# A change to a kernel

A Trainium2 kernel in raw Bass. Each change is traced through the code before it is run; then its result is given, and at the end why.

## The inputs

The reference program's inputs, by name, type and shape:

~~~text
x: float32 [32, 128, 128]
itok_B_34_63: int32 [32]
fside_Bx16xSxS_0: float32 [32, 16, 128, 128]
itok_B_6_14: int32 [32]
mask_Bx1xSxS_bk0: bool [32, 1, 128, 128]
L0_cond_W_ada: float32 [128, 256]
L0_cond_b_ada: float32 [256]
L0_cond_Wq: float32 [128, 128]
L0_cond_bq: float32 [128]
L0_cond_Wk: float32 [128, 128]
L0_cond_bk: float32 [128]
L0_cond_Wv: float32 [128, 128]
L0_cond_bv: float32 [128]
L0_cond_Wo: float32 [128, 128]
L0_cond_bo: float32 [128]
L0_cond_W1: float32 [128, 512]
L0_cond_b1: float32 [512]
L0_cond_W2: float32 [512, 128]
L0_cond_b2: float32 [128]
L0_cond_g2: float32 [128]
L0_cond_beta2: float32 [128]
L1_cond_ln_g: float32 [128]
L1_cond_ln_b: float32 [128]
L1_cond_subj_emb: float32 [32, 64]
L1_cond_hyp_w1: float32 [64, 128]
L1_cond_hyp_b1: float32 [128]
L1_cond_hyp_w2: float32 [128, 128]
L1_cond_hyp_b2: float32 [128]
L1_cond_sty_w1: float32 [128, 64]
L1_cond_sty_b1: float32 [64]
L1_cond_sty_w2: float32 [64, 256]
L1_cond_sty_b2: float32 [256]
L1_cond_router_w: float32 [128, 8]
L1_cond_exp_w1: float32 [8, 128, 512]
L1_cond_exp_b1: float32 [8, 512]
L1_cond_exp_w2: float32 [8, 512, 128]
L1_cond_exp_b2: float32 [8, 128]
~~~

## The kernel

This version passes the check below. Parts that the changes do not touch are left out, as marked.

~~~python
from contextlib import ExitStack
import numpy as np
import concourse.bass as bass
from concourse import mybir
ALU = mybir.AluOpType
ACT = mybir.ActivationFunctionType
AX = mybir.AxisListType
F32 = mybir.dt.float32
BF16 = mybir.dt.bfloat16
I32 = mybir.dt.int32
U32 = mybir.dt.uint32
U8 = mybir.dt.uint8
P = 128
NB = 32
H, HD = 16, 8
FF = 512
NCH = FF // P
E = 8
TOPK = 2
SLOTS = 8
Q_PART = [0, 0, 0, 1, 1, 1, 2, 2]
K_PART = [0, 1, 2, 0, 1, 2, 0, 1]
BK = 64 + NCH
VC = HD + 1
VW = 8 * VC
MASKED = -3.0e38
W_WIDTH = [2 * P, P, P, P, P, P, 64, 8]
W_AT = [sum(W_WIDTH[:k]) for k in range(len(W_WIDTH))]
W_COLS = sum(W_WIDTH)
ROW = 138
DEST, GATE = 136, 137
TOKENS = NB * P
REGION = TOKENS + P
MAX_TILES = TOPK * TOKENS // P + E - 1
TILES = -(-MAX_TILES // 4) * 4
NOWHERE = 4 * TOPK * TOKENS
EPS, EPS_T = 1e-5, 1e-8
# ... lines 38 to 40 left out
N_COLS = 15
class At:
    def __init__(self, unit, i, c, count):
        self.unit, self.i, self.c, self.count = unit, i, c, count
    @property
    def v(self):
        return self.i * self.unit + self.c
    def ring(self, r):
        return self.c % r
    def turn(self, r):
        return self.i * (self.unit // r) + self.c // r
    def __bool__(self):
        return not isinstance(self.i, int) or 0 <= self.v < self.count
STEP = 4
class Slot:
    def __init__(self, i, b):
        self.i, self.b, self.odd = i, b, b % 2 == 1
    def tile(self, lag):
        return At(STEP, self.i, self.b - lag, TILES)
    def batch(self, lag):
        return At(STEP, self.i, self.b - lag, NB)
    def pair(self, ahead):
        return At(STEP // 2, self.i, (self.b + ahead) // 2, NB // 2)
def batch_at(k):
    return At(STEP, 0, k, NB)
def pair_at(k):
    return At(STEP // 2, 0, k, NB // 2)
def tile_at(k):
    return At(STEP, 0, k, TILES)
def wait(eng, sem, value):
    if not isinstance(value, int) or value > 0:
        eng.wait_ge(sem, value)
def wait_first(eng, *options):
    for exists, sem, value in options:
        if exists:
            wait(eng, sem, value)
            return
def settle(eng, n):
    if not isinstance(n.i, int):
        eng.nop(nofuse=True)
FIRST_SLOT, LAST_SLOT = -4, NB + 5
def all_slots(eng, slot, after=None):
    for s in range(FIRST_SLOT, 2 * STEP):
        slot(Slot(0, s))
        if after and s in after:
            after[s]()
    with eng.Fori(2, NB // STEP - 2) as i:
        for b in range(STEP):
            slot(Slot(i, b))
    for s in range(NB - 2 * STEP, LAST_SLOT + 1):
        slot(Slot(0, s))
def all_tiles(eng, slot):
    for s in range(2 * STEP):
        slot(Slot(0, s))
    with eng.Fori(2, TILES // STEP) as i:
        for b in range(STEP):
            slot(Slot(i, b))
    for s in range(TILES, TILES + 4):
        slot(Slot(0, s))
def build(nc, a, out, phases=3):
    ctx = ExitStack()
    with ctx:
        def sb(name, shape, dt=F32):
            return ctx.enter_context(nc.sbuf_tensor(name, shape, dt))
        def sem(name):
            return ctx.enter_context(nc.semaphore(name))
        part_scr = nc.dram_tensor("part_scr", (2, 6, P, 2 * P), BF16, kind="Internal").ap()
        rows_scr = nc.dram_tensor("rows_scr", (E * REGION, ROW), F32, kind="Internal").ap()
        y_scr = nc.dram_tensor("y_scr", (TOPK * TOKENS + P, P), F32, kind="Internal").ap()
        ident = sb("ident", [P, P])
        ident_b = sb("ident_b", [P, P], BF16)
        before = sb("before", [P, P], BF16)
# ... lines 113 to 118 left out
        w_ada, w_q, w_k, w_v, w_o, hyp_w2, sty_w1, w_r = (
            w_sq[:, at:at + n] for at, n in zip(W_AT, W_WIDTH))
        w_1 = sb("w_1", [P, FF])
        w_2 = sb("w_2", [P, NCH, P])
        cols = sb("cols", [P, N_COLS])
# ... lines 124 to 128 left out
        rows_bc = sb("rows_bc", [P, 3, P])
        bv_bc, bo_bc, b2_bc = (rows_bc[:, k] for k in range(3))
        ints = sb("ints", [P, 2, NB], I32)
        subj = sb("subj", [NB, 64])
        w_64 = sb("w_64", [64, 3 * P])
        hyp_w1, sty_w2 = w_64[:, 0:P], w_64[:, P:3 * P]
        pre = sb("pre", [P, 12, NB])
        scale1 = sb("scale1", [P, NB])
        shift = sb("shift", [P, NB])
# ... lines 138 to 156 left out
        x_in = sb("x_in", [P, 2, 2, P])
        mask_u8 = sb("mask_u8", [P, 2, 2, P], U8)
        mask_b = sb("mask_b", [P, 2, 2, P], BF16)
        x_n = sb("x_n", [P, 2, P])
# ... lines 161 to 185 left out
        mv_f = sb("mv_f", [P, 2, 2, 2])
        mv_2, mv_3, mv_t = (sb(n, [P, 2, 2]) for n in ("mv_2", "mv_3", "mv_t"))
        rs_f = sb("rs_f", [P, 2, 2])
# ... lines 189 to 201 left out
        def res(n):
            return resid[:, bass.ds(n.v, 1), :].rearrange("p o d -> p (o d)")
        def bank(name):
            return ctx.enter_context(nc.psum_tensor(name, [P, 512], F32))
        s_ps = [bank("s_ps0"), bank("s_ps1")]
        t_ps = [bank("t_ps0"), bank("t_ps1")]
        c_ps = bank("c_ps")
        m0, m1, m2 = bank("m0"), bank("m1"), bank("m2")
        w_loaded, c_loaded, e_loaded = sem("w_loaded"), sem("c_loaded"), sem("e_loaded")
        const_ready = sem("const_ready")
        dve_const = sem("dve_const")
        pre_dve, pre_act, pre_pe, style_dve = sem("pre_dve"), sem("pre_act"), sem("pre_pe"), sem("style_dve")
# ... lines 214 to 217 left out
        stack_loaded = [sem(f"stack_loaded{r}") for r in range(2)]
        (p_xt, p_xb, p_qk, p_v, p_s, p_t, p_pv, p_den, p_ct, p_wo, p_n2, p_up, p_dn, p_zt, p_rr, p_pos) = (
            sem(n) for n in ("p_xt", "p_xb", "p_qk", "p_v", "p_s", "p_t", "p_pv", "p_den", "p_ct", "p_wo", "p_n2",
                             "p_up", "p_dn", "p_zt", "p_rr", "p_pos"))
        (a_xt, a_qk, a_exp, a_c, a_ct, a_h2, a_tanh, a_ht, a_rr, a_gate, a_hf, a_mask,
         a_part) = (
            sem(n) for n in ("a_xt", "a_qk", "a_exp", "a_c", "a_ct", "a_h2", "a_tanh", "a_ht", "a_rr", "a_gate", "a_hf",
                             "a_mask", "a_part"))
        (v_statf, v_xn, v_xb, v_v, v_part, v_s, v_ctx, v_x2, v_n2, v_u, v_gelu, v_x3, v_z, v_statt,
         v_hf, v_route, v_pos) = (
            sem(n) for n in ("v_statf", "v_xn", "v_xb", "v_v", "v_part", "v_s", "v_ctx", "v_x2", "v_n2",
                             "v_u", "v_gelu", "v_x3", "v_z", "v_statt", "v_hf", "v_route", "v_pos"))
        v_gates = sem("v_gates")
        v_mv, v_posc, v_hf3, v_rt = sem("v_mv"), sem("v_posc"), sem("v_hf3"), sem("v_rt")
        (g_rf, g_r2, g_r3, g_rt, g_sub, g_b2) = (sem(n) for n in ("g_rf", "g_r2", "g_r3", "g_rt", "g_sub", "g_b2"))
        g_rows = [sem(f"g_rows{r}") for r in range(4)]
        z_rows, z_rows_sp, z_rows_act, t_tab, mp_tab = sem("z_rows"), sem("z_rows_sp"), sem("z_rows_act"), sem("t_tab"), sem("mp_tab")
        b1_ready = sem("b1_ready")
        B1_STEPS = 14
        CONSTS = 27
        PADS_POOL, PADS_SP = 1, 4
        TAB_STEPS = 15
        rows_loaded = [sem(f"rows_loaded{r}") for r in range(4)]
        (mp_t, mp_up, mp_dn, ma_ht, ma_relu, ma_y, mv_meta, mv_w, mv_y) = (
            sem(n) for n in ("mp_t", "mp_up", "mp_dn", "ma_ht", "ma_relu", "ma_y", "mv_meta", "mv_w", "mv_y"))
        y_out = [sem(f"y_out{r}") for r in range(4)]
        y_loaded = [sem(f"y_loaded{r}") for r in range(4)]
        summed, stored = sem("summed"), sem("stored")
        N_C, N_E, N_W = 3, 3 + E, 8
        PART = P * 2 * P
        w_now = [score[:, r].rearrange("p h t -> p (h t)")[:, 0:EXPERT] for r in range(4)]
        block = ctx.enter_context(nc.Block())
        @block.sync
        def _(sp):
            def load(dst, src, sem_):
                sp.dma_start(dst, src).then_inc(sem_, 16)
            load(ints[:], a["ints"].rearrange("(o k) b -> o k b", o=1).broadcast_to((P, 2, NB)), c_loaded)
            load(cols[:], a["cols"], c_loaded)
            load(x_in[:, 0], a["x"][0:2].rearrange("b t d -> t b d"), x_loaded[0])
            load(w_sq[:], a["w_sq"], c_loaded)
            load(x_in[:, 1], a["x"][2:4].rearrange("b t d -> t b d"), x_loaded[1])
            load(rows_bc[:], a["rows"].rearrange("(o k) d -> o k d", o=1).broadcast_to((P, 3, P)), w_loaded)
            load(subj[:], a["subj_emb"], w_loaded)
# ... lines 261 to 265 left out
            def load_x(j):
                wait(sp, v_xn, 2 * (j.v - 1))
                settle(sp, j)
                sp.dma_start(x_in[:, j.ring(2)], a["x"][bass.ds(j.v * 2, 2)].rearrange("b t d -> t b d")).then_inc(
                    x_loaded[j.ring(2)], 16)
            def load_mask(j):
                wait(sp, a_mask, j.v - 1)
                settle(sp, j)
                sp.dma_start(mask_u8[:, j.ring(2)], a["mask"][bass.ds(j.v * 2, 2)].rearrange("b q k -> q b k")).then_inc(
                    mask_loaded[j.ring(2)], 16)
            def load_bias(n):
                wait(sp, p_t, 4 * (n.v - 3))
                settle(sp, n)
                for h0 in (0, 8):
                    sp.dma_start(score[:, n.ring(4), h0:h0 + 8],
                                 a["bias"][bass.ds(n.v, 1), h0:h0 + 8].rearrange("o h q k -> q (o h) k")).then_inc(
                        bias_loaded[n.ring(4)], 16)
            def store_parts(j):
                if not isinstance(j.v, int) or j.v >= 2:
                    sp.wait_ge(stack_loaded[j.ring(2)], 16 * 12 * (j.turn(2)))
                settle(sp, j)
                sp.wait_ge(v_part, 4 * (j.v + 1))
                settle(sp, j)
                for half in range(2):
                    sp.dma_start(part_scr[j.ring(2), 3 * half:3 * half + 3].rearrange("a p t -> p a t"),
                                 qk_p[:, :, half, :]).then_inc(parts_stored, 16)
# ... lines 292 to 310 left out
            def load_experts():
                sp.dma_start(w_e[:, :, X_W1:X_W2], a["exp_w1"].rearrange("e p n -> p e n")).then_inc(e_loaded, 16)
                for e in range(E):
                    sp.dma_start(w_e[:, e, X_W2:X_B1].rearrange("p (c n) -> p c n", c=NCH),
                                 a["exp_w2"][e].rearrange("(c p) n -> p c n", p=P)).then_inc(e_loaded, 16)
                sp.dma_start(w_e[:, :, X_B1:X_B2], a["exp_b1"]).then_inc(e_loaded, 16)
                sp.dma_start(w_e[:, :, X_B2:EXPERT],
                             a["exp_b2"].rearrange("(o e) n -> o e n", o=1).broadcast_to((P, E, P))).then_inc(e_loaded, 16)
            def slot(s):
                if isinstance(s.i, int) and s.b == 2:
                    load_experts()
# ... lines 322 to 339 left out
            for r in range(4):
                sp.wait_ge(g_rows[r], 32 * NB // 4)
            sp.wait_ge(z_rows, 16 * PADS_POOL)
            sp.wait_ge(z_rows_sp, 16 * (E - PADS_SP))
            sp.wait_ge(z_rows_act, 16 * (PADS_SP - PADS_POOL))
            sp.wait_ge(t_tab, TAB_STEPS)
            def load_rows(n):
                wait(sp, mp_t, n.v - 3)
                settle(sp, n)
                wait(sp, mv_meta, n.v - 3)
                settle(sp, n)
                first = sp.value_load(tab[0:1, 1, bass.ds(n.v, 1)], min_val=0, max_val=E * REGION - P)
                sp.dma_start(rows_in[:, n.ring(4)], rows_scr[bass.ds(first, P), :]).then_inc(rows_loaded[n.ring(4)], 16)
            load_rows(tile_at(0))
            load_rows(tile_at(1))
            def tile_slot(s):
                if s.tile(-2):
                    load_rows(s.tile(-2))
# ... lines 358 to 371 left out
        def _(pool):
            def step(ins, n):
                ins.then_inc(const_ready, 1)
                pool.wait_ge(const_ready, n)
# ... lines 376 to 396 left out
            def sub(n, half):
                pool.wait_ge(v_s, 4 * n.v + 2 * half + 2)
                h0 = 8 * half
                sl = score[:, n.ring(4), h0:h0 + 8, :]
                nc.gpsimd.tensor_tensor(sl, sl, top[:, n.ring(2), h0:h0 + 8].unsqueeze(2).broadcast_to((P, 8, P)),
                                        ALU.subtract).then_inc(g_sub, 1)
            def scatter(n):
                pool.wait_ge(v_gates, 2 * n.v + 2)
                pool.wait_ge(v_pos, 2 * n.v + 2)
                settle(pool, n)
                for k in range(TOPK):
                    nc.gpsimd.indirect_dma_start(
                        rows_scr[:, :], bass.IndirectOffsetOnAxis(ap=slot_i[:, n.ring(4), k:k + 1], axis=0),
                        row[:, n.ring(4), k, :], None).then_inc(g_rows[n.ring(4)], 16)
            def slot(s):
                if s.batch(1):
                    sub(s.batch(1), 1)
# ... lines 414 to 436 left out
                if not s.odd and s.pair(6):
                    j = s.pair(6)
                    pool.wait_ge(v_statf, 4 * j.v + 4)
                    nc.gpsimd.tensor_tensor(rs_f[:, j.ring(2)], mv_f[:, j.ring(2), :, 1], m_half[:, 0:2],
                                            ALU.pow).then_inc(g_rf, 1)
            for c in (0, ):
                j = pair_at(c)
                pool.wait_ge(v_statf, 4 * j.v + 4)
                nc.gpsimd.tensor_tensor(rs_f[:, j.ring(2)], mv_f[:, j.ring(2), :, 1], m_half[:, 0:2],
                                        ALU.pow).then_inc(g_rf, 1)
            for hh in range(2):
                for r in range(2):
# ... lines 449 to 460 left out
            def tile_slot(s):
                n = s.tile(3)
                if n:
                    pool.wait_ge(ma_y, n.v + 1)
                    settle(pool, n)
                    nc.gpsimd.indirect_dma_start(
                        y_scr[:, :], bass.IndirectOffsetOnAxis(ap=dest_i[:, n.ring(4):n.ring(4) + 1], axis=0),
                        y_g[:, n.ring(4)], None, bounds_check=TOPK * TOKENS - 1,
                        oob_is_err=False).then_inc(y_out[n.ring(4)], 16)
            all_tiles(pool, tile_slot)
        @block.scalar
        def _(act):
            def once(ins):
                ins.then_inc(pre_act, 1)
            act.wait_ge(pre_dve, 9)
            once(nc.scalar.activation(pre[:, 5], pre[:, 4], ACT.Sin))
            act.wait_ge(pre_act, 1)
            once(nc.scalar.activation(pre[:, 6], pre[:, 5], ACT.Silu))
            act.wait_ge(pre_pe, 2)
            once(nc.scalar.activation(shift[:], m1[:, 0:NB], ACT.Identity, bias=cols[:, C_BADA_H:C_BADA_H + 1]))
            def style_1():
                act.wait_ge(pre_pe, 4)
                once(nc.scalar.activation(pre[:, 7], t_ps[0][:, 0:NB], ACT.Relu, bias=cols[:, C_HB1:C_HB1 + 1]))
            def style_2():
                act.wait_ge(pre_pe, 5)
                once(nc.scalar.activation(pre[:, 8], t_ps[1][:, 0:NB], ACT.Identity, bias=cols[:, C_HB2:C_HB2 + 1]))
            def style_3():
                act.wait_ge(pre_pe, 6)
                once(nc.scalar.activation(pre[0:64, 9], c_ps[0:64, 0:NB], ACT.Relu, bias=cols[0:64, C_SB1:C_SB1 + 1]))
            def style_4():
                act.wait_ge(pre_pe, 8)
                once(nc.scalar.activation(beta[:], t_ps[1][:, 0:NB], ACT.Identity, bias=cols[:, C_SB2B:C_SB2B + 1]))
            def style_5():
                act.wait_ge(style_dve, 4)
                once(nc.scalar.activation(pre[:, 10], pre[:, 1], ACT.Exp))
                act.wait_ge(pre_act, 8)
                once(nc.scalar.activation(pre[:, 11], pre[:, 10], ACT.Ln, bias=1.0))
            def exps(n, c):
                act.wait_ge(p_t, 4 * n.v + c + 1)
                wait(act, p_pv, 4 * n.v + c - 1)
                nc.scalar.activation(prob[:, c % 2], t_ps[c % 2][:, :], ACT.Exp).then_inc(a_exp, 1)
            def slot(s):
                n = s.batch(2)
                if n:
                    act.wait_ge(p_pv, 4 * n.v + 4)
                    wait(act, p_den, n.v)
                    nc.scalar.activation(ctx_u[:, :], c_ps[0:VW, 0:2 * P], ACT.Copy).then_inc(a_c, 1)
                n = s.batch(6)
                if n:
                    act.wait_ge(p_rr, n.v + 1)
                    wait(act, g_rows[n.ring(4)], 32 * n.turn(4))
                    nc.scalar.activation(row[:, n.ring(4), :, 0:P + E],
                                         m0[:, 0:P + E].unsqueeze(1).broadcast_to((P, TOPK, P + E)),
                                         ACT.Copy).then_inc(a_rr, 1)
                p = s.batch(1)
                if p:
                    exps(p, 0)
                if not s.odd and s.pair(4):
                    j = s.pair(4)
                    act.wait_ge(p_xt, j.v + 1)
                    wait(act, p_v, j.v - 1)
                    act.wait_ge(pre_act, 3)
                    act.wait_ge(pre_dve, 10)
                    for b in range(2):
                        nc.scalar.activation(x_t[:, j.ring(2), b * P:(b + 1) * P], m0[:, b * P:(b + 1) * P],
                                             ACT.Identity, bias=shift[:, bass.ds(j.v * 2 + b, 1)],
                                             scale=scale1[:, bass.ds(j.v * 2 + b, 1)]).then_inc(a_xt, 1)
                if s.odd and s.pair(3):
                    j = s.pair(3)
                    act.wait_ge(p_qk, j.v + 1)
                    act.wait_ge(pre_dve, 11)
                    wait(act, v_part, 4 * j.v)
                    nc.scalar.activation(qk_f[:, 0:2 * P], m0[:, 0:2 * P], ACT.Identity,
                                         bias=cols[:, C_BQ:C_BQ + 1], scale=float(HD) ** -0.5).then_inc(a_qk, 1)
                    nc.scalar.activation(qk_f[:, 2 * P:4 * P], m0[:, 2 * P:4 * P], ACT.Identity,
                                         bias=cols[:, C_BK:C_BK + 1]).then_inc(a_qk, 1)
                    act.wait_ge(a_qk, 2 * j.v + 2)
                    wait(act, parts_stored, 32 * j.v)
                    nc.scalar.activation(qk_p[:, 0].rearrange("p a t -> p (a t)"), qk_f[:], ACT.Copy).then_inc(a_part, 1)
                n = s.batch(3)
                if n:
                    act.wait_ge(p_n2, n.v + 1)
                    wait(act, p_up, n.v)
                    nc.scalar.activation(h_2[:], m2[:, 0:P], ACT.Identity, bias=cols[:, C_BETA2:C_BETA2 + 1],
                                         scale=cols[:, C_G2:C_G2 + 1]).then_inc(a_h2, 1)
                if p:
                    exps(p, 1)
                n = s.batch(2)
                if n:
                    act.wait_ge(p_ct, n.v + 1)
                    wait(act, p_wo, n.v)
                    nc.scalar.activation(ctx_t[:], m1[:, 0:P], ACT.Copy).then_inc(a_ct, 1)
                n = s.batch(3)
                if n:
# ... lines 555 to 572 left out
                if n:
                    act.wait_ge(p_zt, n.v + 1)
                    nc.scalar.activation(h_t[:, n.ring(2)], m0[:, 0:P], ACT.Identity, bias=cols[:, C_LNB:C_LNB + 1],
                                         scale=cols[:, C_LNG:C_LNG + 1]).then_inc(a_ht, 1)
                if s.odd and s.pair(1):
                    j = s.pair(1)
# ... lines 579 to 590 left out
            def tile_slot(s):
                n = s.tile(0)
                if n:
                    act.wait_ge(mp_t, n.v + 1)
                    wait(act, mp_up, n.v - 1)
                    nc.scalar.activation(h_mt[:, n.ring(2)], t_ps[n.ring(2)][:, 0:P], ACT.Copy).then_inc(ma_ht, 1)
                n = s.tile(1)
                if n:
# ... lines 599 to 604 left out
                n = s.tile(2)
# ... lines 606 to 612 left out
        def _(dve):
            seen = [0]
            def once(ins):
                ins.then_inc(pre_dve, 1)
                seen[0] += 1
                dve.wait_ge(pre_dve, seen[0])
            def stats_f(j, between=()):
                r = j.ring(2)
                dve.wait_ge(x_loaded[r], 16 * (j.turn(2) + 1))
                settle(dve, j)
                for b in range(2):
                    nc.vector.bn_stats(stat_f[:, b], x_in[:, r, b]).then_inc(v_statf, 1)
                dve.wait_ge(v_statf, 4 * j.v + 2)
                settle(dve, j)
                for b in range(2):
                    nc.vector.bn_aggr(mv_f[:, r, b], stat_f[:, b]).then_inc(v_mv, 1)
                while between:
                    between.pop(0)()
                dve.wait_ge(v_mv, 2 * j.v + 2)
                wait(dve, g_rf, j.v - 1)
                nc.vector.tensor_scalar(mv_f[:, r, :, 1], mv_f[:, r, :, 1], EPS, None, ALU.add).then_inc(v_statf, 2)
            stats_f(pair_at(0))
            dve.wait_ge(c_loaded, 16 * N_C)
            dve.wait_ge(const_ready, 10)
            once(nc.vector.tensor_copy(pre[:, 0], ints[:, 0]))
            once(nc.vector.tensor_scalar(pre[:, 0], pre[:, 0], 0.01, 4000.0, ALU.mult, ALU.mult))
            once(nc.vector.tensor_scalar(pre[:, 1], pre[:, 0], cols[:, C_FREQ:C_FREQ + 1], None, ALU.mult))
            two_pi = 2 * np.pi
            c1 = 6.28125
            c2 = float(np.float32(np.floor((two_pi - c1) * 2 ** 20) / 2 ** 20))
            c3 = float(np.float32(two_pi - c1 - c2))
            magic = 1.5 * 2 ** 23
            once(nc.vector.tensor_scalar(pre[:, 2], pre[:, 1], 1.0 / two_pi, cols[:, C_PHASE:C_PHASE + 1],
                                         ALU.mult, ALU.add))
            once(nc.vector.tensor_scalar(pre[:, 2], pre[:, 2], magic, magic, ALU.add, ALU.subtract))
            once(nc.vector.scalar_tensor_tensor(pre[:, 3], pre[:, 2], -c1, pre[:, 1], ALU.mult, ALU.add))
            once(nc.vector.scalar_tensor_tensor(pre[:, 4], pre[:, 2], -c2, pre[:, 3], ALU.mult, ALU.add))
            once(nc.vector.scalar_tensor_tensor(pre[:, 3], pre[:, 2], -c3, pre[:, 4], ALU.mult, ALU.add))
            dve.wait_ge(pre_dve, 8)
            nc.vector.tensor_scalar(pre[:, 2], cols[:, C_PHASE:C_PHASE + 1].broadcast_to((P, NB)), two_pi, None,
                                    ALU.mult).then_inc(dve_const, 1)
            dve.wait_ge(dve_const, 1)
            nc.vector.tensor_tensor(pre[:, 4], pre[:, 3], pre[:, 2], ALU.add).then_inc(dve_const, 1)
            dve.wait_ge(dve_const, 2)
            once(nc.vector.tensor_scalar(pre[:, 4], pre[:, 4], float(np.float32(3.1415925)),
                                         -float(np.float32(3.1415925)), ALU.min, ALU.max))
            dve.wait_ge(pre_pe, 1)
            once(nc.vector.tensor_scalar(scale1[:], m0[:, 0:NB], cols[:, C_BADA_S:C_BADA_S + 1], 1.0,
                                         ALU.add, ALU.add))
            once(nc.vector.tensor_scalar(cols[:, C_BQ:C_BQ + 1], cols[:, C_BQ:C_BQ + 1], float(HD) ** -0.5, None,
                                         ALU.mult))
            once(nc.vector.tensor_scalar(pre[0:NB, 2], ints[0:NB, 1], iota_p[0:NB, 0:1], None, ALU.is_equal))
            styled = [0]
            def style(ins):
                styled[0] += 1
                ins.then_inc(style_dve, 1)
                dve.wait_ge(style_dve, styled[0])
            def style_0():
                dve.wait_ge(pre_pe, 3)
                style(nc.vector.tensor_copy(pre[0:64, 3], c_ps[0:64, 0:NB]))
            def style_4():
                dve.wait_ge(pre_pe, 7)
                style(nc.vector.tensor_scalar(gamma[:, :, 0], t_ps[0][:, 0:NB], cols[:, C_SB2G:C_SB2G + 1], None,
                                              ALU.add))
                style(nc.vector.tensor_scalar(pre[:, 0], gamma[:, :, 0], -1.0, None, ALU.mult))
                style(nc.vector.tensor_tensor(pre[:, 1], pre[:, 0], gamma[:, :, 0], ALU.min))
            def style_5():
                dve.wait_ge(pre_act, 9)
                style(nc.vector.scalar_tensor_tensor(gamma[:, :, 0], gamma[:, :, 0], 0.0, pre[:, 11],
                                                     ALU.max, ALU.add))
                style(nc.vector.tensor_scalar(gamma[:, :, 0], gamma[:, :, 0], EPS_T, None, ALU.add))
                style(nc.vector.tensor_scalar(gamma[:, :, 1], gamma[:, :, 0], -1.0, None, ALU.mult))
            def norm_f(j):
                r = j.ring(2)
                dve.wait_ge(g_rf, j.v + 1)
                wait(dve, p_xt, j.v)
                for b in range(2):
                    nc.vector.tensor_scalar(x_n[:, b], x_in[:, r, b], mv_f[:, r, b, 0:1], rs_f[:, r, b:b + 1],
                                            ALU.subtract, ALU.mult).then_inc(v_xn, 1)
            def scores(n, c, *between):
                between = list(between) + [None] * (4 - len(between))
                if n:
                    if c == 0:
                        dve.wait_ge(bias_loaded[n.ring(4)], 32 * (n.turn(4) + 1))
                        wait(dve, g_sub, 2 * (n.v - 1))
                    dve.wait_ge(p_s, 4 * n.v + c + 1)
                    settle(dve, n)
                for k, step in enumerate(between):
                    if n:
                        h = 4 * c + k
                        ins = nc.vector.tensor_tensor_reduce(
                            score[:, n.ring(4), h, :], s_ps[c % 2][:, k * P:(k + 1) * P], score[:, n.ring(4), h, :],
                            1.0, -3.4e38, ALU.add, ALU.max, top[:, n.ring(2), h:h + 1])
                        if k == 3:
                            ins.then_inc(v_s, 1)
                    if step:
                        step()
            def stats(n, src, st, mv, eps, s_, k):
                if not n:
                    return ()
                def first():
                    if k == 4:
                        dve.wait_ge(s_, k * n.v + 1)
                        settle(dve, n)
                    nc.vector.bn_stats(st[:], src).then_inc(s_, 1)
                def second():
                    dve.wait_ge(s_, k * n.v + k - 2)
                    settle(dve, n)
                    nc.vector.bn_aggr(mv[:, n.ring(2)], st[:]).then_inc(s_, 1)
                def third():
                    dve.wait_ge(s_, k * n.v + k - 1)
                    nc.vector.tensor_scalar(mv[:, n.ring(2), 1:2], mv[:, n.ring(2), 1:2], eps, None,
                                            ALU.add).then_inc(s_, 1)
                return first, second, third
            norm_f(pair_at(0))
            made = [0]
            def make(ins):
                made[0] += 1
                ins.then_inc(b1_ready, 1)
                dve.wait_ge(b1_ready, made[0])
            def b1_part(k):
                rows = slice(32 * k, 32 * k + NCH)
                if k == 0:
                    dve.wait_ge(w_loaded, 16 * N_W)
                    make(nc.vector.memset(b1_p[:], 0.0))
                    make(nc.vector.memset(sel[:], 0.0))
                src = b1_f[rows]
                for m in range(k):
                    make(nc.vector.tensor_copy(b1_t[rows, m], src))
                    make(nc.vector.tensor_tensor(b1_r[rows, m], src, b1_t[rows, m], ALU.subtract))
                    src = b1_r[rows, m]
                make(nc.vector.tensor_copy(b1_p[rows], src))
                make(nc.vector.tensor_copy(sel[rows], ident_b[rows, rows].unsqueeze(2).broadcast_to((NCH, NCH, P))))
            def both(one, other):
                def pair(k):
                    def step():
                        for chain in (one, other):
                            if k < len(chain):
                                chain[k]()
                    return step
                return [pair(k) for k in range(max(len(one), len(other)))]
            def places(n):
                def pick_rows():
                    nc.vector.tensor_tensor(pick[:], hot[:, n.ring(2)], pos[:].unsqueeze(1).broadcast_to((P, TOPK, E)),
                                            ALU.mult).then_inc(v_posc, 1)
                def put_dest():
                    wait(dve, g_rows[n.ring(4)], 32 * n.turn(4))
                    nc.vector.tensor_copy(row[:, n.ring(4), :, DEST],
                                          dest_tab[:, bass.ds(n.v, 1), :]).then_inc(v_posc, 2)
                def sum_rows():
                    dve.wait_ge(v_posc, 5 * n.v + 4)
                    nc.vector.tensor_reduce(slot_f[:], pick[:], AX.X, ALU.add).then_inc(v_posc, 1)
                def put_rows():
                    dve.wait_ge(v_posc, 5 * n.v + 5)
                    nc.vector.tensor_copy(slot_i[:, n.ring(4)], slot_f[:]).then_inc(v_pos, 1)
                return pick_rows, put_dest, sum_rows, put_rows
            def gates(n):
                dve.wait_ge(a_gate, n.v + 1)
                for k in range(TOPK):
                    nc.vector.tensor_scalar(row[:, n.ring(4), k, GATE:GATE + 1], gate[:, 1:2], k - 0.5, 0.5,
                                            ALU.mult, ALU.add).then_inc(v_gates, 1)
            def slot(s):
                n = s.batch(3)
                if n:
                    dve.wait_ge(g_r2, n.v + 1)
                    wait(dve, p_n2, n.v)
                    nc.vector.tensor_scalar(n_2[:], res(n), mv_2[:, n.ring(2), 0:1],
                                            rs_2[:, n.ring(2):n.ring(2) + 1], ALU.subtract, ALU.mult).then_inc(v_n2, 1)
                n = s.batch(4)
                if n:
# ... lines 783 to 785 left out
                    nc.vector.scalar_tensor_tensor(res(n), m2[:, 0:P], 0.5,
                                                   x_2b[:], ALU.mult, ALU.add).then_inc(v_x3, 1)
                n = s.batch(4)
                chain = stats(n, res(n), stat_3, mv_3, EPS, v_x3, 4) if n else ()
# ... lines 790 to 793 left out
                if n:
# ... lines 795 to 799 left out
                    nc.vector.tensor_tensor(ctx_n[:].rearrange("p (h d) -> p h d", d=HD), c9[:, :, 0:HD],
                                            r_den[:].unsqueeze(2).broadcast_to((P, H, HD)), ALU.mult).then_inc(v_ctx, 1)
                n = s.batch(6)
                if n:
# ... lines 804 to 807 left out
                    def find(n=n, lg=lg):
                        dve.wait_ge(v_rt, 4 * n.v + 1)
                        settle(dve, n)
                        nc.vector.max_index(ix8[:], top8[:], lg).then_inc(v_rt, 1)
                        wait(dve, a_gate, n.v)
                        nc.vector.tensor_tensor(gate[:, 0:1], top8[:, 1:2], top8[:, 0:1],
                                                ALU.subtract).then_inc(v_route, 2)
                    def to_float(n=n):
                        dve.wait_ge(v_rt, 4 * n.v + 2)
                        nc.vector.tensor_copy(ix_f[:], ix8[:, 0:TOPK]).then_inc(v_rt, 1)
                    def one_hot(n=n):
                        dve.wait_ge(v_rt, 4 * n.v + 3)
                        nc.vector.tensor_tensor(hot[:, n.ring(2)], ix_f[:].unsqueeze(2).broadcast_to((P, TOPK, E)),
                                                iota_e[:].unsqueeze(1).broadcast_to((P, TOPK, E)),
                                                ALU.is_equal).then_inc(v_rt, 1)
                    def both_hot(n=n):
                        dve.wait_ge(v_rt, 4 * n.v + 4)
                        wait(dve, p_pos, n.v)
                        nc.vector.tensor_tensor(hot_b[:], hot[:, n.ring(2), 0], hot[:, n.ring(2), 1],
                                                ALU.add).then_inc(v_route, 1)
# ... lines 828 to 850 left out
                if n:
# ... lines 852 to 855 left out
                    nc.vector.tensor_tensor(coef[:, 0:2], gamma[:, bass.ds(n.v, 1), :].rearrange("p o k -> p (o k)"),
                                            rs_t[:, r:r + 1].broadcast_to((P, 2)), ALU.mult).then_inc(v_hf3, 1)
                    dve.wait_ge(v_hf3, n.v + 1)
                    nc.vector.scalar_tensor_tensor(coef[:, 2:3], mv_t[:, r, 0:1], coef[:, 1:2], b_n,
                                                   ALU.mult, ALU.add).then_inc(v_hf, 1)
                n = s.batch(4)
                if n:
                    dve.wait_ge(g_r3, n.v + 1)
                    wait(dve, p_zt, n.v)
                    nc.vector.tensor_scalar(z_3[:], res(n), mv_3[:, n.ring(2), 0:1],
                                            rs_3[:, n.ring(2):n.ring(2) + 1], ALU.subtract, ALU.mult).then_inc(v_z, 1)
                scores(s.batch(0), 2)
                n = s.batch(3)
                if n:
                    dve.wait_ge(a_tanh, n.v + 1)
                    wait(dve, p_dn, n.v)
                    nc.vector.scalar_tensor_tensor(act_1[:], up_t[:], 1.0,
                                                   m2[:, :].rearrange("p (c t) -> p c t", c=NCH),
                                                   ALU.add, ALU.mult).then_inc(v_gelu, 1)
                if s.odd and s.pair(5):
                    norm_f(s.pair(5))
                if s.odd and s.pair(3):
                    j = s.pair(3)
                    dve.wait_ge(a_part, j.v + 1)
                    flat = [qk_p[:, k].rearrange("p a t -> p (a t)") for k in range(3)]
                    nc.vector.tensor_tensor(qk_r[:], qk_f[:], flat[0], ALU.subtract).then_inc(v_part, 2)
                n = s.batch(2)
                if n:
# ... lines 884 to 887 left out
                if m:
                    dve.wait_ge(p_pos, m.v + 1)
                    nc.vector.tensor_tensor(pos[:], m1[:, 3 * P:3 * P + E], count[:], ALU.add).then_inc(v_posc, 1)
                scores(s.batch(0), 3, *(stats(n, res(n), stat_2, mv_2, EPS, v_x2, 4) if n else ()))
                if m:
                    dve.wait_ge(v_posc, 5 * m.v + 1)
                    nc.vector.tensor_tensor(count[:], m1[:, 3 * P + E:3 * P + 2 * E], count[:], ALU.add).then_inc(v_pos, 1)
                if s.odd and s.pair(3):
                    dve.wait_ge(v_part, 4 * j.v + 2)
                    nc.vector.tensor_copy(flat[1], qk_r[:]).then_inc(v_part, 1)
                    dve.wait_ge(v_part, 4 * j.v + 3)
                    nc.vector.tensor_tensor(flat[2], qk_r[:], flat[1], ALU.subtract).then_inc(v_part, 1)
                n = s.batch(4)
                if n:
                    dve.wait_ge(a_ht, n.v + 1)
                    settle(dve, n)
                chain = list(stats(n, h_t[:, n.ring(2)], stat_t, mv_t, EPS_T, v_statt, 3)) if n else []
                if chain:
                    chain.pop(0)()
                if not s.odd and s.pair(6):
                    stats_f(s.pair(6), chain)
                for step in chain:
                    step()
            def last_places():
                n = batch_at(NB - 1)
                for step in places(n):
                    step()
                gates(n)
            def tile_rounding():
                dve.wait_ge(const_ready, 11)
                nc.vector.tensor_scalar(base_e[:], base_e[:], 0.5 - 0.5 / P, None, ALU.add).then_inc(dve_const, 1)
            all_slots(dve, slot, {-4: lambda: (style_0(), tile_rounding()), -2: lambda: b1_part(0), -1: lambda: b1_part(1),
                                  0: style_4, 1: style_5, 2: lambda: b1_part(2)})
            last_places()
            steps = [0]
            def table(ins, n=1):
                steps[0] += n
                ins.then_inc(t_tab, n)
                dve.wait_ge(t_tab, steps[0])
            V = nc.vector
            dve.wait_ge(v_pos, 2 * NB)
            dve.wait_ge(const_ready, 12)
            table(V.tensor_scalar(pad_f[:], count[:], iota_p[:, 0:1], None, ALU.add))
            table(V.tensor_copy(pad_i[:], pad_f[:]))
            table(V.scalar_tensor_tensor(run[:, 0, 4:], count[:], 1.0 / P, base_e[:], ALU.mult, ALU.add))
            table(V.tensor_scalar(run[:, 0, 4:], run[:, 0, 4:], magic, magic, ALU.add, ALU.subtract))
            for k in range(3):
                table(V.tensor_tensor(run[:, k + 1, 4:], run[:, k, 4:], run[:, k, 4 - 2 ** k:4 + E - 2 ** k], ALU.add))
            table(V.tensor_scalar(past[:, 1], run[:, 0, 4:], -float(P), float(REGION), ALU.mult, ALU.add))
            table(V.tensor_scalar(past[:, 0, 0:E - 1], run[:, 3, 4:3 + E], iota_p[:, 0:1], None, ALU.is_le))
            table(V.tensor_reduce(tc[:, 0:1], past[:, 0, 0:E - 1], AX.X, ALU.add))
# ... lines 939 to 946 left out
            def fetch_expert(n):
                e = dve.value_load(tab[0:1, 0, bass.ds(n.v, 1)], min_val=0, max_val=E - 1)
                wait(dve, mv_y, n.v - 3)
                nc.vector.tensor_copy(w_now[n.ring(4)], w_e[:, bass.ds(e, 1), :].rearrange("p o f -> p (o f)")).then_inc(
                    mv_w, 1)
            fetch_expert(tile_at(0))
            def tile_slot(s):
                if s.tile(-1):
                    fetch_expert(s.tile(-1))
                n = s.tile(2)
# ... lines 957 to 961 left out
                n = s.tile(0)
# ... lines 963 to 965 left out
                    wait(dve, y_out[r], 16 * n.turn(4))
                    nc.vector.tensor_copy(dest_i[:, r:r + 1], rows_in[:, r, DEST:DEST + 1])
                    nc.vector.tensor_copy(gate_m[:, r:r + 1], rows_in[:, r, GATE:GATE + 1]).then_inc(mv_meta, 1)
            all_tiles(dve, tile_slot)
            for c in range(4):
                dve.wait_ge(y_loaded[c], 32)
                for k in range(TOPK):
                    nc.vector.tensor_tensor(resid[:, 8 * c:8 * c + 8, :], resid[:, 8 * c:8 * c + 8, :],
                                            score[:, c, 8 * k:8 * k + 8, :], ALU.add).then_inc(summed, 1)
                    dve.wait_ge(summed, 2 * c + k + 1)
        @block.tensor
        def _(pe):
            mm = nc.tensor.matmul
            pe.wait_ge(c_loaded, 16 * N_C)
            pe.wait_ge(pre_act, 2)
            mm(m0[:, 0:NB], w_ada[:, 0:P], pre[:, 6], start=True, stop=True).then_inc(pre_pe, 1)
            mm(m1[:, 0:NB], w_ada[:, P:2 * P], pre[:, 6], start=True, stop=True).then_inc(pre_pe, 1)
            pe.wait_ge(w_loaded, 16 * N_W)
            pe.wait_ge(pre_dve, 12)
            mm(c_ps[0:64, 0:NB], subj[:], pre[0:NB, 2], start=True, stop=True).then_inc(pre_pe, 1)
            def style_1():
                pe.wait_ge(style_dve, 1)
                mm(t_ps[0][:, 0:NB], hyp_w1, pre[0:64, 3], start=True, stop=True).then_inc(pre_pe, 1)
            def style_2():
                pe.wait_ge(pre_act, 4)
                mm(t_ps[1][:, 0:NB], hyp_w2, pre[:, 7], start=True, stop=True).then_inc(pre_pe, 1)
            def style_3():
                pe.wait_ge(pre_act, 5)
                mm(c_ps[0:64, 0:NB], sty_w1, pre[:, 8], start=True, stop=True).then_inc(pre_pe, 1)
                pe.wait_ge(const_ready, 18)
            def style_4():
                pe.wait_ge(pre_act, 6)
                mm(t_ps[0][:, 0:NB], sty_w2[:, 0:P], pre[0:64, 9], start=True, stop=True).then_inc(pre_pe, 1)
                mm(t_ps[1][:, 0:NB], sty_w2[:, P:2 * P], pre[0:64, 9], start=True, stop=True).then_inc(pre_pe, 1)
                pe.wait_ge(style_dve, 2)
                pe.wait_ge(pre_act, 7)
                pe.wait_ge(const_ready, CONSTS)
            def scores(n, c):
                j_r, b = (n.c // 2) % 2, n.c % 2
                if c == 0:
                    pe.wait_ge(stack_loaded[j_r], 16 * 12 * (n.turn(4) + 1))
                    pe.wait_ge(a_mask, n.turn(2) + 1)
                wait(pe, v_s, 4 * n.v + c - 1)
                ps = s_ps[c % 2]
                mm(ps[:, :], ident_b[:], mask_b[:, j_r, b].unsqueeze(1).broadcast_to((P, 4, P)), start=True, stop=False,
                   skip_group_check=True)
                for k in range(2):
                    pr = 2 * c + k
                    ins = mm(ps[:, k * 2 * P:(k + 1) * 2 * P], q_st[:, j_r, pr, b * P:(b + 1) * P],
                             k_st[:, j_r, :, pr, b * P:(b + 1) * P], start=False, stop=True,
                             skip_group_check=True)
                ins.then_inc(p_s, 1)
            def turn(n, c):
                if c % 2 == 0:
                    pe.wait_ge(g_sub, 2 * n.v + c // 2 + 1)
                wait(pe, a_exp, 4 * n.v + c - 1)
                for k in range(4):
                    ins = pe.transpose(t_ps[c % 2][:, k * P:(k + 1) * P], score[:, n.ring(4), 4 * c + k, :], ident[:])
                ins.then_inc(p_t, 1)
            def values(n, c):
                if c == 0:
                    wait(pe, a_c, n.v)
                    pe.wait_ge(v_v, n.v + 1)
                pe.wait_ge(a_exp, 4 * n.v + c + 1)
                for k in range(4):
                    h = 4 * c + k
                    ins = mm(c_ps[0:VW, (h // 8) * P:(h // 8 + 1) * P], v_pad[:, n.ring(4), h // 8, h % 8, :],
                             prob[:, c % 2, k * P:(k + 1) * P], start=(h % 8 == 0), stop=(h % 8 == 7))
                ins.then_inc(p_pv, 1)
            def slot(s):
                n, p = s.batch(0), s.batch(1)
                if p:
# ... lines 1038 to 1042 left out
                if not s.odd and s.pair(4):
                    j = s.pair(4)
                    pe.wait_ge(v_xn, 2 * j.v + 2)
                    wait_first(pe, rr6, zt5, (s.pair(0), v_v, 2 * s.pair(0).v + 2), (s.pair(3), a_qk, 2 * s.pair(2).v + 2))
                    for b in range(2):
                        ins = pe.transpose(m0[:, b * P:(b + 1) * P], x_n[:, b], ident[:])
                    ins.then_inc(p_xt, 1)
                if s.odd and s.pair(3):
                    j = s.pair(3)
                    pe.wait_ge(a_xt, 2 * j.v + 2)
                    wait_first(pe, rr6, zt5, (True, v_xb, s.pair(3).v + 1))
                    mm(m0[:, 0:2 * P], w_q, x_t[:, j.ring(2)], start=True, stop=True)
                    mm(m0[:, 2 * P:4 * P], w_k, x_t[:, j.ring(2)], start=True, stop=True).then_inc(p_qk, 1)
                if s.batch(2):
                    d = s.batch(2)
# ... lines 1058 to 1086 left out
                if s.batch(2):
                    d = s.batch(2)
                    pe.wait_ge(v_ctx, 2 * d.v + 2)
                    pe.transpose(m1[:, 0:P], ctx_n[:], ident[:]).then_inc(p_ct, 1)
                if s.batch(3):
                    d = s.batch(3)
# ... lines 1093 to 1105 left out
                if s.batch(4):
                    d = s.batch(4)
                    pe.wait_ge(v_z, d.v + 1)
                    wait_first(pe, (not s.odd and s.pair(4), v_xb, s.pair(4).v + 1),
                               (s.odd and s.pair(1), v_v, 2 * s.pair(1).v + 2), rr6, zt5)
                    pe.transpose(m0[:, 0:P], z_3[:], ident[:]).then_inc(p_zt, 1)
                if s.batch(2):
                    pe.wait_ge(a_ct, s.batch(2).v + 1)
# ... lines 1114 to 1119 left out
                if s.batch(2):
                    d = s.batch(2)
                    mm(m1[:, 0:P], ctx_t[:], w_o, start=True, stop=True).then_inc(p_wo, 1)
                if p:
                    values(p, 2)
# ... lines 1125 to 1127 left out
                    scores(n, 3)
                if s.batch(5):
                    d = s.batch(5)
                    pe.wait_ge(a_hf, d.v + 1)
                    wait_first(pe, (s.batch(4), a_ht, s.batch(4).v + 1), rr6)
                    pe.transpose(m0[:, 0:P], h_f[:], ident[:])
                    mm(m0[:, P:P + E], h_f[:], w_r, start=True, stop=True).then_inc(p_rr, 1)
                if s.batch(3):
                    d = s.batch(3)
                    pe.wait_ge(v_gelu, d.v + 1)
                    for c in range(NCH):
                        ins = mm(m2[:, 0:P], act_1[:, c], w_2[:, c], start=(c == 0), stop=(c == NCH - 1))
                    ins.then_inc(p_dn, 1)
                if p:
                    values(p, 3)
            all_slots(pe, slot, {-3: style_1, -2: style_2, -1: style_3, 0: style_4,
                                 2: lambda: pe.wait_ge(b1_ready, B1_STEPS)})
            pe.wait_ge(t_tab, TAB_STEPS - 1)
            mm(c_ps[0:1, 0:P], tc[:, 0:1], ident[:], start=True, stop=True)
            mm(c_ps[0:1, P:2 * P], tc[:, 3:4], ident[:], start=True, stop=True).then_inc(mp_tab, 1)
            pe.wait_ge(t_tab, TAB_STEPS)
            pe.wait_ge(e_loaded, 16 * N_E)
            def tile_slot(s):
                n = s.tile(1)
                if n:
                    pe.wait_ge(ma_ht, n.v + 1)
                    pe.wait_ge(mv_w, n.v + 1)
                    wait(pe, ma_relu, n.v - 1)
                    for c in range(NCH):
                        ins = mm(s_ps[n.ring(2)][:, c * P:(c + 1) * P], w_now[n.ring(4)][:, X_W1 + c * P:X_W1 + (c + 1) * P],
                                 h_mt[:, n.ring(2)], start=True, stop=True)
                    ins.then_inc(mp_up, 1)
                n = s.tile(0)
                if n:
                    pe.wait_ge(rows_loaded[n.ring(4)], 16 * (n.turn(4) + 1))
                    wait(pe, ma_ht, n.v - 1)
                    pe.transpose(t_ps[n.ring(2)][:, 0:P], rows_in[:, n.ring(4), 0:P], ident[:]).then_inc(mp_t, 1)
                n = s.tile(2)
                if n:
# ... lines 1167 to 1174 left out
def kernel(**inputs):
    import concourse.bacc as _bacc
    from concourse.bass_utils import run_bass_kernel_spmd as _run
    def heads_last(w):
        return w.reshape(w.shape[:-1] + (8, 2, HD)).transpose(*range(w.ndim - 1), w.ndim, w.ndim + 1, w.ndim - 1).reshape(
            w.shape)
# ... lines 1181 to 1207 left out
    a = {k[3:-5]: nc.dram_tensor(k, v.shape, mybir.dt.from_np(v.dtype), kind="ExternalInput").ap()
         for k, v in arrays.items()}
    out = nc.dram_tensor("out_0_dram", (NB, P, P), F32, kind="ExternalOutput").ap()
# ... lines 1211 to 1214 left out
~~~

## The check

Each version is built for the chip and then run in the instruction-level simulator with its race detector on. The run must end, and the outputs must be finite and agree with the reference within bounds. A version can fail by a data race, a semaphore race, a deadlock, NaN or inf, wrong values, a read of memory that it has not written, or a refusal by the build. The simulator fills memory that was never written with NaN and refuses most reads of bytes that still belong to an earlier tile. The race detector takes semaphore waits and drains, with what follows from them, as order. Queue order serves between TensorE's matmuls and transposes, except in the row-tile case below; on another engine it does not order a compute instruction's write after an earlier compute instruction's read, whatever the distance. It also counts as data races, when nothing orders them, two engines on one PSUM bank and 32-partition quadrant, reads included; two matmuls from different row tiles of one tiling mode into one bank and quadrant; and two Pool instructions in which different Q7 cores both read or both write the same 16 partitions, the cores being counted from each operand's start partition. A wait on an engine's compute instruction covers its earlier compute instructions. Most reads of SBUF or PSUM bytes last written under another tensor's name are refused, padding included.

## Change 1, to the kernel above

~~~diff
--- before.py
+++ after.py
@@ -235,7 +235,7 @@
         b1_ready = sem("b1_ready")
         B1_STEPS = 14
         CONSTS = 27
-        PADS_POOL, PADS_SP = 1, 4
+        PADS_POOL, PADS_SP = 2, 5
         TAB_STEPS = 15
         rows_loaded = [sem(f"rows_loaded{r}") for r in range(4)]
         (mp_t, mp_up, mp_dn, ma_ht, ma_relu, ma_y, mv_meta, mv_w, mv_y) = (
@@ -477,7 +477,7 @@
             act.wait_ge(pre_act, 1)
             once(nc.scalar.activation(pre[:, 6], pre[:, 5], ACT.Silu))
             act.wait_ge(pre_pe, 2)
-            once(nc.scalar.activation(shift[:], m1[:, 0:NB], ACT.Identity, bias=cols[:, C_BADA_H:C_BADA_H + 1]))
+            once(nc.scalar.activation(shift[:], t_ps[1][:, 0:NB], ACT.Identity, bias=cols[:, C_BADA_H:C_BADA_H + 1]))
             def style_1():
                 act.wait_ge(pre_pe, 4)
                 once(nc.scalar.activation(pre[:, 7], t_ps[0][:, 0:NB], ACT.Relu, bias=cols[:, C_HB1:C_HB1 + 1]))
@@ -520,7 +520,7 @@
                     act.wait_ge(p_xt, j.v + 1)
                     wait(act, p_v, j.v - 1)
                     act.wait_ge(pre_act, 3)
-                    act.wait_ge(pre_dve, 10)
+                    act.wait_ge(pre_dve, 12)
                     for b in range(2):
                         nc.scalar.activation(x_t[:, j.ring(2), b * P:(b + 1) * P], m0[:, b * P:(b + 1) * P],
                                              ACT.Identity, bias=shift[:, bass.ds(j.v * 2 + b, 1)],
@@ -528,7 +528,7 @@
                 if s.odd and s.pair(3):
                     j = s.pair(3)
                     act.wait_ge(p_qk, j.v + 1)
-                    act.wait_ge(pre_dve, 11)
+                    act.wait_ge(pre_dve, 10)
                     wait(act, v_part, 4 * j.v)
                     nc.scalar.activation(qk_f[:, 0:2 * P], m0[:, 0:2 * P], ACT.Identity,
                                          bias=cols[:, C_BQ:C_BQ + 1], scale=float(HD) ** -0.5).then_inc(a_qk, 1)
@@ -656,12 +656,20 @@
             dve.wait_ge(dve_const, 2)
             once(nc.vector.tensor_scalar(pre[:, 4], pre[:, 4], float(np.float32(3.1415925)),
                                          -float(np.float32(3.1415925)), ALU.min, ALU.max))
-            dve.wait_ge(pre_pe, 1)
-            once(nc.vector.tensor_scalar(scale1[:], m0[:, 0:NB], cols[:, C_BADA_S:C_BADA_S + 1], 1.0,
-                                         ALU.add, ALU.add))
             once(nc.vector.tensor_scalar(cols[:, C_BQ:C_BQ + 1], cols[:, C_BQ:C_BQ + 1], float(HD) ** -0.5, None,
                                          ALU.mult))
             once(nc.vector.tensor_scalar(pre[0:NB, 2], ints[0:NB, 1], iota_p[0:NB, 0:1], None, ALU.is_equal))
+            def norm_f(j):
+                r = j.ring(2)
+                dve.wait_ge(g_rf, j.v + 1)
+                wait(dve, p_xt, j.v)
+                for b in range(2):
+                    nc.vector.tensor_scalar(x_n[:, b], x_in[:, r, b], mv_f[:, r, b, 0:1], rs_f[:, r, b:b + 1],
+                                            ALU.subtract, ALU.mult).then_inc(v_xn, 1)
+            norm_f(pair_at(0))
+            dve.wait_ge(pre_pe, 1)
+            once(nc.vector.tensor_scalar(scale1[:], t_ps[0][:, 0:NB], cols[:, C_BADA_S:C_BADA_S + 1], 1.0,
+                                         ALU.add, ALU.add))
             styled = [0]
             def style(ins):
                 styled[0] += 1
@@ -682,13 +690,6 @@
                                                      ALU.max, ALU.add))
                 style(nc.vector.tensor_scalar(gamma[:, :, 0], gamma[:, :, 0], EPS_T, None, ALU.add))
                 style(nc.vector.tensor_scalar(gamma[:, :, 1], gamma[:, :, 0], -1.0, None, ALU.mult))
-            def norm_f(j):
-                r = j.ring(2)
-                dve.wait_ge(g_rf, j.v + 1)
-                wait(dve, p_xt, j.v)
-                for b in range(2):
-                    nc.vector.tensor_scalar(x_n[:, b], x_in[:, r, b], mv_f[:, r, b, 0:1], rs_f[:, r, b:b + 1],
-                                            ALU.subtract, ALU.mult).then_inc(v_xn, 1)
             def scores(n, c, *between):
                 between = list(between) + [None] * (4 - len(between))
                 if n:
@@ -724,7 +725,6 @@
                     nc.vector.tensor_scalar(mv[:, n.ring(2), 1:2], mv[:, n.ring(2), 1:2], eps, None,
                                             ALU.add).then_inc(s_, 1)
                 return first, second, third
-            norm_f(pair_at(0))
             made = [0]
             def make(ins):
                 made[0] += 1
@@ -733,7 +733,6 @@
             def b1_part(k):
                 rows = slice(32 * k, 32 * k + NCH)
                 if k == 0:
-                    dve.wait_ge(w_loaded, 16 * N_W)
                     make(nc.vector.memset(b1_p[:], 0.0))
                     make(nc.vector.memset(sel[:], 0.0))
                 src = b1_f[rows]
@@ -916,6 +915,7 @@
             def tile_rounding():
                 dve.wait_ge(const_ready, 11)
                 nc.vector.tensor_scalar(base_e[:], base_e[:], 0.5 - 0.5 / P, None, ALU.add).then_inc(dve_const, 1)
+            dve.wait_ge(w_loaded, 16 * N_W)
             all_slots(dve, slot, {-4: lambda: (style_0(), tile_rounding()), -2: lambda: b1_part(0), -1: lambda: b1_part(1),
                                   0: style_4, 1: style_5, 2: lambda: b1_part(2)})
             last_places()
@@ -978,11 +978,12 @@
             mm = nc.tensor.matmul
             pe.wait_ge(c_loaded, 16 * N_C)
             pe.wait_ge(pre_act, 2)
-            mm(m0[:, 0:NB], w_ada[:, 0:P], pre[:, 6], start=True, stop=True).then_inc(pre_pe, 1)
-            mm(m1[:, 0:NB], w_ada[:, P:2 * P], pre[:, 6], start=True, stop=True).then_inc(pre_pe, 1)
-            pe.wait_ge(w_loaded, 16 * N_W)
-            pe.wait_ge(pre_dve, 12)
-            mm(c_ps[0:64, 0:NB], subj[:], pre[0:NB, 2], start=True, stop=True).then_inc(pre_pe, 1)
+            mm(t_ps[0][:, 0:NB], w_ada[:, 0:P], pre[:, 6], start=True, stop=True).then_inc(pre_pe, 1)
+            mm(t_ps[1][:, 0:NB], w_ada[:, P:2 * P], pre[:, 6], start=True, stop=True).then_inc(pre_pe, 1)
+            def style_0():
+                pe.wait_ge(w_loaded, 16 * N_W)
+                pe.wait_ge(pre_dve, 11)
+                mm(c_ps[0:64, 0:NB], subj[:], pre[0:NB, 2], start=True, stop=True).then_inc(pre_pe, 1)
             def style_1():
                 pe.wait_ge(style_dve, 1)
                 mm(t_ps[0][:, 0:NB], hyp_w1, pre[0:64, 3], start=True, stop=True).then_inc(pre_pe, 1)
@@ -1140,7 +1141,7 @@
                     ins.then_inc(p_dn, 1)
                 if p:
                     values(p, 3)
-            all_slots(pe, slot, {-3: style_1, -2: style_2, -1: style_3, 0: style_4,
+            all_slots(pe, slot, {-4: style_0, -3: style_1, -2: style_2, -1: style_3, 0: style_4,
                                  2: lambda: pe.wait_ge(b1_ready, B1_STEPS)})
             pe.wait_ge(t_tab, TAB_STEPS - 1)
             mm(c_ps[0:1, 0:P], tc[:, 0:1], ident[:], start=True, stop=True)
~~~

### Trace

**Step 1. The diff, hunk by hunk.**
- `PADS_POOL, PADS_SP` go from 1, 4 to 2, 5; they set SP's closing waits on `z_rows`, `z_rows_sp`, `z_rows_act`.
- ACT reads `shift`'s source from `t_ps[1]`, not `m1`.
- ACT's wait before `x_t` goes from `pre_dve` 10 to 12.
- ACT's wait before `qk_f` goes from `pre_dve` 11 to 10.
- DVE: `scale1` moves after the `C_BQ` scaling and the `is_equal`, and reads `t_ps[0]`, not `m0`; `norm_f` and its first call move ahead of it.
- The old `norm_f` definition and call go.
- `w_loaded` leaves `b1_part(0)` and goes in before DVE's `all_slots`.
- PE: the two ada matmuls write `t_ps[0]`, `t_ps[1]`; the subject matmul becomes `style_0`, with its `w_loaded` wait and `pre_dve` 11.
- PE's hook table gains `-4: style_0`.

**Step 2. Pad counts.** SP now waits for `z_rows` at 16·2 = 32, `z_rows_sp` at 16·(8−5) = 48, `z_rows_act` at 16·(5−2) = 48. Before, these were 16, 64, 48. The shares are 2+3+3 = 8 = E. Would each producer issue that many? The loops that zero the pads are left out, so this stays unseen; the names in the printed waits suggest the same constants drive them. Regions do not overlap: a region has 4096+128 rows, and a pad starts at most 4096 rows into its region.

**Step 3. Renumbering of `pre_dve`.** The `once` calls give: 1 copy, 2 and 3 scaling, 4 and 5 rounding, 6 to 8 range reduction, 9 the clamp of `pre[:, 4]`. New: 10 `C_BQ`, 11 `is_equal`, 12 `scale1`. ACT's Sin waits for 9, unchanged. `x_t` reads `scale1` and waits for 12. `qk_f` reads `cols[:, C_BQ]` and waits for 10. PE's `subj` matmul reads `pre[0:NB, 2]` and waits for 11. Every consumer meets its producer, and only DVE raises the semaphore, waiting after each, so no other increment can satisfy a wait.

**Step 4. Operands of the moved DVE instructions.** `C_BQ` scaling and `is_equal` no longer sit behind `pre_pe` 1. They need `cols` and `ints` (waited by `c_loaded` 16·3) and `iota_p` (covered by `const_ready` 10, as far as the left-out constants show). `is_equal` overwrites `pre[0:NB, 2]`, last read by the add into `pre[:, 4]`; `dve.wait_ge(dve_const, 2)` follows that read. No other engine has read `pre[:, 2]` yet. Closed.

**Step 5. `norm_f(pair_at(0))` earlier.** It waits `g_rf` 1. Pool raises that after `v_statf` 4: two from `bn_stats`, two from the EPS add in `stats_f(pair_at(0))`, which is DVE's first work. Could Pool be held by something DVE does only after `norm_f`? Pool's printed code before that pow needs only `v_statf`; its constants come from the chain on `const_ready`, whose middle lines are not shown. `x_in[:, 0]` was waited through `x_loaded[0]`; `mv_f` column 0 through `v_mv` 2. `x_n` has no earlier reader, and `wait(dve, p_xt, 0)` is empty. The closure is defined before both uses. Nothing in it reads `scale1`.

**Step 6. Banks `t_ps[0]` and `t_ps[1]`.** PE writes `t_ps[0]` (`pre_pe` 1), then `t_ps[1]` (`pre_pe` 2). DVE reads bank `t_ps[0]` after 1, ACT bank `t_ps[1]` after 2. The Trainium skill's PSUM page makes two engines on one bank and quadrant a collision, so the readers need separate banks from PE's concurrent writes: while DVE reads `t_ps[0]`, PE writes `t_ps[1]`, a separate tensor of 512 fp32, one full bank.

The next write of `t_ps[0]` is `style_1`, after `pe.wait_ge(style_dve, 1)`. DVE raises that in its `style_0`, after `scale1` has been waited for by `once`. The next write of `t_ps[1]` is `style_2`, after `pre_act` 4; `shift` is ACT's third and `style_1` its fourth, so the wait covers `shift`'s read. First scores transposes into `t_ps` come at slot 1, behind the style waits. Each matmul has `start=True`, so old bits do not matter. DVE and ACT may read PSUM as fp32.

**Step 7. `m0` and `m1`.** PE slot −4 takes `pair(4)` = pair 0 and waits `v_xn` 2 before transposing into `m0`. Formerly `v_xn` also ordered `scale1`'s read of `m0` before that; now no such read exists, nor of `m1` by `shift`. The wait was lost with its hazard.

**Step 8. What PE loses ahead of slot −4.** The waits on `w_loaded` and `pre_dve` 12 no longer precede it. The slot reads `x_n` and `ident`. `norm_f` is issued after DVE's `const_ready` 10 wait, so `v_xn` 2 carries the same constants that `pre_dve` 12 carried. `w_ada`, `w_q`, `w_k`, `w_v`, `w_o`, `hyp_w2`, `sty_w1`, `w_r` are slices of `w_sq`, which rides on `c_loaded`, already waited. `subj` and `w_64` are used only in hooks from `style_0` on. The `p_xb` work of this slot is left out; the printed `wait_first` on `v_xb` before `m0` is refilled suggests it uses `m0` and `x_t`.

**Step 9. DVE's lost cover.** DVE's `v_xb` step could add `bo_bc` from `rows_bc`, formerly covered through PE's early `w_loaded` wait. Does slot −4 now read it unwaited? The new `dve.wait_ge(w_loaded, 16 * N_W)` stands before `all_slots`, so this and `b1_f` at −2 are covered. The memsets in `b1_part(0)` need no load.

**Step 10. Deadlock.** The chain at the start: DVE reaches `pre_dve` 9; ACT gives `pre_act` 1, 2; PE gives `pre_pe` 1, 2; DVE gives `v_xn` 2 and `pre_dve` 12; ACT gives `pre_act` 3. PE slot −4 gets `v_xn` 2, transposes; ACT's slot −4 has `pre_act` 3 and `pre_dve` 12 and makes `x_t`. DVE's slot −4 does `stats_f` of pair 1, whose `x_in[:, 1]` is loaded in SP's opening list and whose `g_rf` wait is 0.

After the slot, DVE's `style_0` waits `pre_pe` 3. PE's `style_0` is the hook after its own slot −4, and needs `w_loaded` and `pre_dve` 11. PE's slot −4 needs nothing from DVE's `style_0`, so there is no cycle. At −3 PE's `style_1` gets `style_dve` 1, ACT's gets `pre_pe` 4. The printed `w_loaded` loads need no DVE progress; the remaining ones are not shown.

**Step 11. Numbering of `pre_pe`.** The order stays 1, 2 ada, 3 subject, 4 `style_1`, 5, 6, then 7 and 8. Later slots, the middle loop (i from 2, `Fori(2, 6)`) and the tail never touch the moved hooks, since `after` applies only to the static head. For pair 1, ACT's waits of 12 and 10 are already met. `c_ps` gets its first write in `style_0`; its next, `style_3`, waits `pre_act` 5, which through ACT's and PE's chain follows `style_dve` 1, raised on DVE's read.

**Step 12. Weighing.** No fault appears in the printed lines. The riskiest new access is PE's `style_1` write into `t_ps[0]` after DVE's `scale1` read, closed by `pe.wait_ge(style_dve, 1)`. Residual doubt lies in the unseen pad loops and in unseen reads of slot −4. The forecast is a pass; were it to fail, a data race around slot −4 would be the likeliest form.

Verdict before the run: it passes the check (chance of passing: 90 in 100).

### Result

The version passed the check.

## Why change 1 passed

A near version failed with a data race:

~~~text
RaceCondition: Single-core race (core 0)
READ(rows_bc) without proper synchronization with prior op WRITE(rows_bc) that updates w_loaded to 16, but this READ only waited on w_loaded >= 0. The prior op is SDMA packets on HWDGE queue of SP (qSPDynamicHW) engines 0,1,2,3,4,5,6,7,8,9,10,11,12,13,14,15 (#5 on engine 0).
Prior Instruction I-57 :  SP DMACopy out=[dt.float32@rows_bc_set:[[384, 128], [1, 384]]] in=[dt.float32@in_rows_dram_set:[[0, 128], [1, 384]]] queue=qSPDynamicHW mode=Copy oob_is_err=True cce_op=AluOpType.bypass single_packet=False ant_dge_precooked=True  update:S[w_loaded]+=16
[cut]
~~~

From that version to this one:

~~~diff
--- before.py
+++ after.py
@@ -734,5 +734,4 @@
                 rows = slice(32 * k, 32 * k + NCH)
                 if k == 0:
-                    dve.wait_ge(w_loaded, 16 * N_W)
                     make(nc.vector.memset(b1_p[:], 0.0))
                     make(nc.vector.memset(sel[:], 0.0))
@@ -917,4 +916,5 @@
                 dve.wait_ge(const_ready, 11)
                 nc.vector.tensor_scalar(base_e[:], base_e[:], 0.5 - 0.5 / P, None, ALU.add).then_inc(dve_const, 1)
+            dve.wait_ge(w_loaded, 16 * N_W)
             all_slots(dve, slot, {-4: lambda: (style_0(), tile_rounding()), -2: lambda: b1_part(0), -1: lambda: b1_part(1),
                                   0: style_4, 1: style_5, 2: lambda: b1_part(2)})
~~~

The change moves PE's `pe.wait_ge(w_loaded, 16 * N_W)` from ahead of PE's slot −4 into `style_0`, a hook after it. In the kernel before the change, any DVE wait on PE's slot −4 work inherited that wait. Now it does not, so a DVE read of `rows_bc` in its own slot −4, which the printed lines do not show, loses its cover. From DVE's `style_0` on, `dve.wait_ge(pre_pe, 3)` would supply it again, but that hook also comes after the slot.

`dve.wait_ge(w_loaded, 16 * N_W)` directly before `all_slots(dve, ...)` keeps it right. All 8 loads, 16 each, must have landed before any DVE slot runs. The near version had that wait only inside `b1_part(0)`, the hook after slot −2. Its message names `rows_bc`, written by SP's DMA, read with `w_loaded >= 0`. The reading instruction is cut; likely it is DVE's left-out addition of a `rows_bc` row in slot −4, since moving a DVE wait cured it.

The deciding rule comes from the message and the check: a read of what SP's DMA writes needs a semaphore wait, or what follows from one, after the write. The Trainium skill's DMA page agrees that data has landed only at the full count. The reused banks hold too: `style_1` overwrites `t_ps[0]` after `style_dve` 1, and `style_2` overwrites `t_ps[1]` after `pre_act` 4.

On a chip. No chip run of this version is shown, and a pass in the simulator leaves that open.

The trace in hindsight. The forecast was right. Step 9 decided it: it asked whether slot −4 reads `rows_bc` unwaited and closed that with the wait before `all_slots`. Its reader, `bo_bc` in the `v_xb` step, was a guess at left-out lines; the message confirms `rows_bc` but not the row or instruction.

Step 7 is false in "The wait was lost with its hazard": `pe.wait_ge(v_xn, 2 * j.v + 2)` still stands in PE's slot; only the ordering of `scale1`'s read that it carried is gone.

Steps 2, 5 and 8 rested partly on left-out pad loops, constants and `p_xb` work. The pass settles those doubts for the check: the pad counts are met, Pool reaches the first `pow`, and slot −4 has no unordered read.

To carry over. When a load's wait on one engine is moved past work that another engine waits for, find which reads on that other engine had inherited it. Then check that a direct wait, or another wait that still carries it, stands before the first such read, not merely before the first printed use of another buffer.
